# A change to a kernel

A Trainium2 kernel in Tile. Each change is traced through the code before it is run; then its result is given, and at the end why.

## The inputs

From the reference program:

~~~python
kernel_name = 'mk_macaron_d2_jaxref_r8_d034b1'
~~~

The reference program's inputs, by name, type and shape:

~~~text
L0_attn_x: float32 [8, 256, 128]
L0_attn_Wqkv: float32 [384, 128]
L0_attn_Wproj: float32 [128, 128]
L0_attn_bproj: float32 [128]
L0_ffn_norm_g: float32 [128]
L0_ffn_norm_b: float32 [128]
L0_ffn_slot_g: float32 [128]
L0_ffn_slot_b: float32 [128]
L0_ffn_scale: float32 [1]
L0_ffn_slot_embeds: float32 [16, 64, 128]
L0_ffn_Wg: float32 [16, 128, 256]
L0_ffn_bg: float32 [16, 256]
L0_ffn_Wu: float32 [16, 128, 256]
L0_ffn_bu: float32 [16, 256]
L0_ffn_Wd: float32 [16, 256, 128]
L0_ffn_bd: float32 [16, 128]
L1_attn_Wq: float32 [128, 128]
L1_attn_Wk: float32 [128, 128]
L1_attn_Wv: float32 [128, 128]
L1_attn_Wo: float32 [128, 128]
L1_attn_bo: float32 [128]
L1_attn_proj: float32 [16, 32, 8]
L1_ffn_w1_w: float32 [512, 128]
L1_ffn_w1_s: float32 [512]
L1_ffn_w2_w: float32 [512, 128]
L1_ffn_w2_s: float32 [512]
L1_ffn_h1_w: float32 [512, 512]
L1_ffn_h1_s: float32 [512]
L1_ffn_h2_w: float32 [512, 512]
L1_ffn_h2_s: float32 [512]
L1_ffn_w3_w: float32 [128, 512]
L1_ffn_w3_s: float32 [128]
~~~

## The kernel

This version passes the check below. Lines that stand in the diff are not repeated here, as marked.

~~~python
from contextlib import ExitStack
import concourse.bass as bass
import concourse.tile as tile
from concourse import mybir
from concourse.bass import ts
from concourse.masks import make_identity
from concourse._compat import with_exitstack
F32 = mybir.dt.float32
AF = mybir.ActivationFunctionType
ALU = mybir.AluOpType
AX = mybir.AxisListType
P = 128
@with_exitstack
# ... lines 14 to 49 stand in the diff
        if turn[0] % 2:
            nc.vector.tensor_copy(dst, src)
        else:
            nc.scalar.copy(dst, src)
    def load(name, shape, src=None, eng=nc.sync):
# ... lines 55 to 85 stand in the diff
    w1 = load("w1T", [P, NH])
    w2w = load("w2T", [P, NH])
    s1 = load("s1", [P, NO])
# ... lines 89 to 97 stand in the diff
    wv = load("WvT", [P, D])
    wo = load("WoT", [P, D])
    bo = load("bo", [P, D], i["bo"].partition_broadcast(P))
    proj = load("projT", [P, M])
    ident = const.tile([P, P], F32, tag="ident", name="ident")
    make_identity(nc, ident)
    def block_mask(n, value, name):
        w = P // n
        t = const.tile([P, n], F32, tag=name, name=name)
        nc.gpsimd.memset(t, value)
        nc.gpsimd.affine_select(
            out=t, in_=t, compare_op=ALU.is_ge, fill=0.0, base=0,
            pattern=[[-w, n]], channel_multiplier=1,
        )
        nc.gpsimd.affine_select(
            out=t, in_=t, compare_op=ALU.is_ge, fill=0.0, base=w - 1,
            pattern=[[w, n]], channel_multiplier=-1,
        )
        return t
    m16 = block_mask(H, 1.0, "m16")
# ... lines 118 to 164 stand in the diff
        proj.unsqueeze(1).to_broadcast([P, H, M]),
# ... lines 166 to 175 stand in the diff
            got = front(n)
            if before is not None:
# ... lines 178 to 521 stand in the diff
    from concourse.bass_utils import run_bass_kernel_spmd
    def get(name):
        return np.asarray(inputs[name])
    def columns(a):
# ... lines 526 to 540 stand in the diff
        **{k + "T": get("L1_attn_" + k).T for k in ("Wq", "Wk", "Wv", "Wo")},
        "bo": get("L1_attn_bo"),
        "projT": get("L1_attn_proj").transpose(0, 2, 1).reshape(P, -1),
        **{k + "T": get(f"L1_ffn_{k}_w").T for k in ("w1", "w2", "h1", "h2", "w3")},
        "s1": columns(get("L1_ffn_w1_s")),
        "s2": columns(get("L1_ffn_w2_s")),
        "hs1": columns(get("L1_ffn_h1_s")),
        "hs2": columns(get("L1_ffn_h2_s")),
        "s3": get("L1_ffn_w3_s"),
    }
    nc = bacc.Bacc("TRN2", target_bir_lowering=False, num_devices=1)
    arrays, aps = {}, {}
    for name, a in laid.items():
        a = np.ascontiguousarray(a)
        arrays[f"in_{name}"] = a
        aps[name] = nc.dram_tensor(
            f"in_{name}", a.shape, mybir.dt.from_np(a.dtype), kind="ExternalInput"
        ).ap()
    out = nc.dram_tensor("out_0", (8, 256, 128), F32, kind="ExternalOutput").ap()
    with tile.TileContext(nc) as tc:
        macaron_kernel(tc, aps, out)
    return run_bass_kernel_spmd(nc, [arrays], core_ids=[0]).results[0]["out_0"]
~~~

## The check

Each version is built for the chip and then run in the instruction-level simulator with its race detector on. The run must end, and the outputs must be finite and agree with the reference within bounds. A version can fail by a data race, a semaphore race, a deadlock, NaN or inf, wrong values, a read of memory that it has not written, or a refusal by the build. The simulator fills memory that was never written with NaN and refuses most reads of bytes that still belong to an earlier tile. Tile gives a tile its slot at its first write; tiles of one tag take their slots in the order in which the code first writes them, while other ready work may be reordered; a deadlock over slots is found when the kernel is built.

## Change 1, to the kernel above

~~~diff
--- before.py
+++ after.py
@@ -14,36 +14,38 @@
 def macaron_kernel(ctx: ExitStack, tc: tile.TileContext, i: dict, out: bass.AP):
     nc = tc.nc
     B, N, D = out.shape
-    G, BG = 2, 4
     TT = N // P
-    NT = BG * TT
+    NT = B * TT
     E, S, F = 16, 64, 256
     NS = E * S
     NJ = NS // P
     H, DK, M = 16, 8, 32
     NH = 512
     NO = NH // P
+    S1 = S + 1
+    NB = B // 2
     const = ctx.enter_context(tc.tile_pool(name="const", bufs=1))
-    xp = ctx.enter_context(tc.tile_pool(name="xp", bufs=1))
-    yp = ctx.enter_context(tc.tile_pool(name="yp", bufs=2))
+    yp = ctx.enter_context(tc.tile_pool(name="yp", bufs=5))
     ytp = ctx.enter_context(tc.tile_pool(name="ytp", bufs=3))
     b16 = ctx.enter_context(tc.tile_pool(name="b16", bufs=1))
-    b8 = ctx.enter_context(tc.tile_pool(name="b8", bufs=4))
-    w4 = ctx.enter_context(tc.tile_pool(name="w4", bufs=7))
-    w2 = ctx.enter_context(tc.tile_pool(name="w2", bufs=4))
+    b8 = ctx.enter_context(tc.tile_pool(name="b8", bufs=8))
+    w4 = ctx.enter_context(tc.tile_pool(name="w4", bufs=4))
+    wep = ctx.enter_context(tc.tile_pool(name="wep", bufs=3))
     sm = ctx.enter_context(tc.tile_pool(name="sm", bufs=4))
     psa = ctx.enter_context(tc.tile_pool(name="psa", bufs=3, space=bass.MemoryType.PSUM))
     psb = ctx.enter_context(tc.tile_pool(name="psb", bufs=2, space=bass.MemoryType.PSUM))
-    def pa(shape):
-        return psa.tile(shape, F32, tag="a", name="pa")
-    def pb(shape):
-        return psb.tile(shape, F32, tag="b", name="pb")
-    def t4(shape):
-        return w4.tile(shape, F32, tag="w4", name="t4")
-    def t2(shape):
-        return w2.tile(shape, F32, tag="w2", name="t2")
-    def t8(shape):
-        return b8.tile(shape, F32, tag="b8", name="t8")
+    def pa(shape, name="pa"):
+        return psa.tile(shape, F32, tag="a", name=name)
+    def pb(shape, name="pb"):
+        return psb.tile(shape, F32, tag="b", name=name)
+    def t4(shape, name="t4"):
+        return w4.tile(shape, F32, tag="w4", name=name)
+    def t4b(shape, name):
+        return w4.tile(shape, F32, tag="w4b", name=name, bufs=2)
+    def t8(shape, name="t8"):
+        return b8.tile(shape, F32, tag="b8", name=name)
+    def small(shape, name, bufs=None):
+        return sm.tile(shape, F32, tag=name, name=name, bufs=bufs)
     turn = [0]
     def evacuate(dst, src):
         turn[0] += 1
@@ -55,31 +57,23 @@
         t = const.tile(shape, F32, tag=name, name=name)
         eng.dma_start(t, i[name] if src is None else src)
         return t
-    xs = [xp.tile([P, NT, D], F32, tag=f"x{g}", name=f"x{g}") for g in range(G)]
+    x = const.tile([P, NT, D], F32, tag="x", name="x")
     xin = i["L0_attn_x"].rearrange("b (p t) d -> p b t d", t=TT)
     xout = out.rearrange("b (p t) d -> p b t d", t=TT)
-    def x_of(g):
-        return xs[g].rearrange("p (b t) d -> p b t d", t=TT)
-    nc.sync.dma_start(x_of(0), xin[:, 0:BG])
-    se_raw = t4([P, NJ, D])
+    def x_of(b, n=1):
+        return x[:, b * TT : (b + n) * TT, :].rearrange("p (b t) d -> p b t d", t=TT)
+    for q in range(4):
+        nc.sync.dma_start(x_of(2 * q, 2), xin[:, 2 * q : 2 * q + 2])
+    se_raw = t4([P, NJ, D], "se_raw")
     nc.scalar.dma_start(se_raw, i["slot_embeds"].rearrange("(j p) d -> p j d", p=P))
-    ng = load("norm_g", [P, 1])
-    nb = load("norm_b", [P, 1])
-    sg = load("slot_g", [P, 1])
-    sb = load("slot_b", [P, 1])
-    sc = load("scale", [P, 1], i["scale"].partition_broadcast(P))
-    nc.sync.dma_start(x_of(1), xin[:, BG : 2 * BG])
-    wg = const.tile([P, E, F], F32, tag="wg", name="wg")
-    wu = const.tile([P, E, F], F32, tag="wu", name="wu")
-    wd = const.tile([P, E, 2, D], F32, tag="wd", name="wd")
-    bg = load("bg", [P, E, 2], eng=nc.scalar)
-    bu = load("bu", [P, E, 2], eng=nc.scalar)
-    bd = load("bd", [P, E], eng=nc.scalar)
-    for q in range(4):
-        e4 = slice(4 * q, 4 * q + 4)
-        nc.sync.dma_start(wg[:, e4, :], i["Wg"][e4].rearrange("e d f -> d e f"))
-        nc.gpsimd.dma_start(wu[:, e4, :], i["Wu"][e4].rearrange("e d f -> d e f"))
-        nc.sync.dma_start(wd[:, e4], i["Wd"][e4].rearrange("e (c p) o -> p e c o", p=P))
+    sg = load("slot_g", [P, 1], eng=nc.scalar)
+    sb = load("slot_b", [P, 1], eng=nc.scalar)
+    sc = load("scale", [P, 1], i["scale"].partition_broadcast(P), eng=nc.scalar)
+    ng = load("norm_g", [P, 1], eng=nc.scalar)
+    nb = load("norm_b", [P, 1], eng=nc.scalar)
+    bg = load("bg", [P, E, 2], eng=nc.gpsimd)
+    bu = load("bu", [P, E, 2], eng=nc.gpsimd)
+    bd = load("bd", [P, E, D], i["bd"].partition_broadcast(P), eng=nc.gpsimd)
     wqkv = load("WqkvT", [P, 3 * D])
     wproj = load("WprojT", [P, D])
     bproj = load("bproj", [P, D], i["bproj"].partition_broadcast(P))
@@ -89,9 +83,7 @@
     s2 = load("s2", [P, NO])
     hs1 = load("hs1", [P, NO])
     hs2 = load("hs2", [P, NO])
-    h1w = load("h1T", [P, NO, NH], i["h1T"].rearrange("(k p) o -> p k o", p=P))
-    h2w = load("h2T", [P, NO, NH], i["h2T"].rearrange("(k p) o -> p k o", p=P))
-    w3 = load("w3T", [P, NO, D], i["w3T"].rearrange("(k p) o -> p k o", p=P))
+    w3s = load("w3T", [P, NO, D], i["w3T"].rearrange("(k p) o -> p k o", p=P))
     s3 = load("s3", [P, D], i["s3"].partition_broadcast(P))
     wq = load("WqT", [P, D])
     wk = load("WkT", [P, D])
@@ -118,47 +110,52 @@
     half16 = block_mask(H, 0.5, "half16")
     m4 = block_mask(4, 1.0, "m4")
     EPS = 1e-5
-    eps = const.tile([P, 1], F32, tag="eps", name="eps")
-    nc.gpsimd.memset(eps, EPS)
-    eps2 = const.tile([P, 1], F32, tag="eps2", name="eps2")
-    nc.gpsimd.memset(eps2, EPS * EPS)
-    def normalize(y, x, twice):
-        mv = sm.tile([P, NT, 2], F32, tag="mv", name="mv")
-        for t in range(NT):
-            st = sm.tile([P, 6], F32, tag="st", name="st")
+    power = const.tile([P, NJ], F32, tag="power", name="power")
+    nc.gpsimd.memset(power, -0.5)
+    def normalize(y, x, n, twice):
+        mv = small([P, n, 2], "mv")
+        for t in range(n):
+            st = small([P, 6], "st")
             nc.vector.bn_stats(st, x[:, t, :])
             nc.vector.bn_aggr(mv[:, t, :], st)
-        sd = sm.tile([P, NT], F32, tag="sd", name="sd")
-        if twice:
-            nc.scalar.activation(sd, mv[:, :, 1], AF.Sqrt, bias=eps2, scale=1.0 + EPS)
-        else:
-            nc.scalar.activation(sd, mv[:, :, 1], AF.Sqrt, bias=eps, scale=1.0)
-        rs = sm.tile([P, NT], F32, tag="rs", name="rs")
-        nc.vector.reciprocal(rs, sd)
-        for t in range(NT):
-            nc.vector.tensor_scalar(
+        rs = small([P, n], "rs")
+        nc.gpsimd.tensor_scalar(
+            rs, mv[:, :, 1], 1.0 + EPS if twice else 1.0, EPS * EPS if twice else EPS,
+            ALU.mult, ALU.add,
+        )
+        nc.gpsimd.tensor_tensor(rs, rs, power[:, 0:n], ALU.pow)
+        for t in range(n):
+            nc.gpsimd.tensor_scalar(
                 y[:, t, :], x[:, t, :], mv[:, t, 0:1], rs[:, t : t + 1], ALU.subtract, ALU.mult
             )
-    def transposed(y, half, finish):
-        pt = pb([P, 4, P])
-        for t in range(4):
-            nc.tensor.transpose(pt[:, t, :], y[:, 4 * half + t, :], ident)
-        yt = ytp.tile([P, 512], F32, tag="yt", name="yt")
+    def norm(tiles, twice):
+        n = len(tiles)
+        y = yp.tile([P, n, D], F32, tag="y", name="y")
+        normalize(y, x[:, tiles[0] : tiles[0] + n, :], n, twice)
+        return y
+    def transposed(y, n, finish):
+        pt = pb([P, n, P], "pty")
+        for t in range(n):
+            nc.tensor.transpose(pt[:, t, :], y[:, t, :], ident)
+        yt = ytp.tile([P, n * P], F32, tag="yt", name="yt")
         finish(yt, pt.rearrange("p t c -> p (t c)"))
         return yt
     gs = const.tile([P, 1], F32, tag="gs", name="gs")
     bs = const.tile([P, 1], F32, tag="bs", name="bs")
     nc.vector.tensor_mul(gs, sg, sc)
     nc.vector.tensor_mul(bs, sb, sc)
-    se_n = t4([P, NJ, D])
-    normalize(se_n, se_raw, False)
-    seT = const.tile([P, NS], F32, tag="seT", name="seT")
-    pse = pa([P, NJ, P])
+    se_n = t4([P, NJ, D], "se_n")
+    normalize(se_n, se_raw, NJ, False)
+    seT = [const.tile([P, NJ, 2, S], F32, tag=f"seT{k}", name=f"seT{k}") for k in range(2)]
+    pse = pa([P, NJ, P], "pse")
     for j in range(NJ):
         nc.tensor.transpose(pse[:, j, :], se_n[:, j, :], ident)
     nc.vector.tensor_scalar(
-        seT, pse.rearrange("p j c -> p (j c)"), gs, bs, ALU.mult, ALU.add
+        seT[0].rearrange("p j k s -> p (j k s)"), pse.rearrange("p j c -> p (j c)"),
+        gs, bs, ALU.mult, ALU.add,
     )
+    for k in range(2):
+        nc.gpsimd.tensor_copy(seT[1][:, :, k, :], seT[0][:, :, 1 - k, :])
     pbd = const.tile([P, H, M], F32, tag="pbd", name="pbd")
     nc.gpsimd.tensor_tensor(
         pbd,
@@ -166,10 +163,8 @@
         m16.unsqueeze(2).to_broadcast([P, H, M]),
         ALU.mult,
     )
-    s3h = const.tile([P, D], F32, tag="s3h", name="s3h")
-    nc.gpsimd.tensor_scalar(s3h, s3, 0.5, None, ALU.mult)
-    w3s = const.tile([P, NO, D], F32, tag="w3s", name="w3s")
-    nc.gpsimd.tensor_tensor(w3s, w3, s3h.unsqueeze(1).to_broadcast([P, NO, D]), ALU.mult)
+    nc.gpsimd.tensor_scalar(s3, s3, 0.5, None, ALU.mult)
+    nc.gpsimd.tensor_tensor(w3s, w3s, s3.unsqueeze(1).to_broadcast([P, NO, D]), ALU.mult)
     def pipelined(items, front, back):
         before = None
         for n in items:
@@ -178,344 +173,354 @@
                 back(*before)
             before = (n, got)
         back(*before)
-    def moe(g, y):
-        x = xs[g]
+    def dispatch(b, y, slots):
         def affine(dst, src):
             nc.vector.tensor_scalar(dst, src, ng, nb, ALU.mult, ALU.add)
-        yt = [transposed(y, half, affine) for half in range(2)]
-        slots = b16.tile([P, NJ, BG, 2, S], F32, tag="slots", name="slots")
-        comb = [t8([P, NJ, N]) for _ in range(BG)]
-        rsum = sm.tile([P, NT], F32, tag="rsum", name="rsum", bufs=2)
-        ssum = sm.tile([P, NT], F32, tag="ssum", name="ssum", bufs=2)
-        def keys(b):
-            return yt[b // 2][:, (b % 2) * N : (b % 2 + 1) * N]
-        def combine_front(b, t):
-            pl = pa([P, NS])
-            for h in range(2):
-                nc.tensor.matmul(
-                    pl[:, ts(h, 512)], keys(b)[:, ts(t, P)], seT[:, ts(h, 512)],
-                    start=True, stop=True,
-                )
-            mx = sm.tile([P, 1], F32, tag="mx", name="mx")
+        yt = transposed(y, TT, affine)
+        se = seT[b % 2].rearrange("p j k s -> p j (k s)")
+        comb = t8([P, NJ, N], "comb")
+        for h in range(2):
+            pl = pa([P, 4, N], "pl")
+            for j in range(4):
+                nc.tensor.matmul(pl[:, j, :], se[:, 4 * h + j, :], yt, start=True, stop=True)
+            raw = comb[:, 4 * h : 4 * h + 4, :]
+            nc.scalar.copy(raw, pl)
+            mx = small([P, 4], "mx")
             nc.vector.tensor_reduce(mx, pl, AX.X, ALU.max, negate=True)
-            ex = t4([P, NS])
-            n = b * TT + t
-            nc.scalar.activation(ex, pl, AF.Exp, bias=mx, accum_out=ssum[:, n : n + 1])
-            return ex
-        def combine_back(b, t, ex):
-            pt = pa([P, NJ, P])
-            for j in range(NJ):
-                nc.tensor.transpose(pt[:, j, :], ex[:, ts(j, P)], ident)
-            for h in range(2):
-                evacuate(comb[b][:, ts(h, 4), ts(t, P)], pt[:, ts(h, 4), :])
-        def dispatch_front(b, h):
-            pl = pa([P, 4, N])
-            for j in range(4):
-                nc.tensor.matmul(
-                    pl[:, j, :], seT[:, ts(4 * h + j, P)], keys(b), start=True, stop=True
-                )
-            mx = sm.tile([P, 4], F32, tag="mx4", name="mx4")
-            nc.vector.tensor_reduce(mx, pl, AX.X, ALU.max, negate=True)
-            ex = t4([P, 4, N])
-            su = sm.tile([P, 4], F32, tag="su4", name="su4")
+            ex = t4([P, 4, N], "ex")
+            su = small([P, 4], "su")
             for j in range(4):
                 nc.scalar.activation(
-                    ex[:, j, :], pl[:, j, :], AF.Exp,
+                    ex[:, j, :], raw[:, j, :], AF.Exp,
                     bias=mx[:, j : j + 1], accum_out=su[:, j : j + 1],
                 )
-            rs = sm.tile([P, 4], F32, tag="rs4", name="rs4")
+            rs = small([P, 4], "rsu")
             nc.vector.reciprocal(rs, su)
             nc.gpsimd.tensor_tensor(ex, ex, rs.unsqueeze(2).to_broadcast([P, 4, N]), ALU.mult)
-            return ex
-        def dispatch_back(b, h, ex):
-            pt = pa([P, TT, 4, P])
+            pt = pa([P, TT, 4, P], "pt")
+            dm = t4b([P, TT, 4 * P], "dm")
             for t in range(TT):
                 for j in range(4):
                     nc.tensor.transpose(pt[:, t, j, :], ex[:, j, ts(t, P)], ident)
-            dm = t4([P, TT, 4 * P])
+                evacuate(dm[:, t, :], pt[:, t].rearrange("p j c -> p (j c)"))
+            po = pb([P, 4, 2, S], "pos")
             for t in range(TT):
-                evacuate(dm[:, t, :], pt[:, t].rearrange("p j c -> p (j c)"))
-            po = pb([P, 4, P])
-            for t in range(TT):
-                nc.tensor.matmul(
-                    po.rearrange("p j s -> p (j s)"), y[:, b * TT + t, :], dm[:, t, :],
+                nc.tensor.matmul(
+                    po.rearrange("p j k s -> p (j k s)"), y[:, t, :], dm[:, t, :],
                     start=(t == 0), stop=(t == TT - 1),
                 )
+            blocks = slice(1, 3) if b % 2 else slice(0, 4, 3)
             nc.vector.tensor_scalar(
-                slots[:, 4 * h : 4 * h + 4, b].rearrange("p j k s -> p j (k s)"), po, ng, nb,
-                ALU.mult, ALU.add,
-            )
-        steps = []
-        for b in range(BG):
-            for k in range(2):
-                steps += [(dispatch_front, dispatch_back, b, k), (combine_front, combine_back, b, k)]
-        pipelined(steps, lambda s: s[0](*s[2:]), lambda s, ex: s[1](*s[2:], ex))
-        nc.vector.reciprocal(rsum, ssum)
-        nc.vector.tensor_scalar_mul(rsum, rsum, 0.5)
-        def expert_front(e):
-            pe = pa([P, 2, 2, BG * S])
-            rhs = slots[:, e // 2, :, e % 2, :]
-            for k, w in enumerate((wg, wu)):
+                slots[:, 4 * h : 4 * h + 4, b // 2, blocks, 0:S], po, ng, nb, ALU.mult, ALU.add
+            )
+        pm = small([P, N], "pm", bufs=2)
+        nc.vector.tensor_reduce(pm, comb.rearrange("p j n -> p n j"), AX.X, ALU.max)
+        pt = pb([P, TT, P], "ptm")
+        for t in range(TT):
+            nc.tensor.transpose(pt[:, t, :], pm[:, ts(t, P)], ident)
+        mn = small([P, TT], "mn")
+        nc.vector.tensor_reduce(mn, pt, AX.X, ALU.max)
+        pbc = pb([P, N], "pbc")
+        for t in range(TT):
+            nc.tensor.matmul(
+                pbc[:, ts(t, P)], mn[:, t : t + 1].to_broadcast([P, P]), ident,
+                start=True, stop=True,
+            )
+        mb = small([P, N], "mb", bufs=2)
+        nc.scalar.copy(mb, pbc)
+        for h in range(2):
+            raw = comb[:, 4 * h : 4 * h + 4, :]
+            nc.gpsimd.tensor_tensor(
+                raw, raw, mb.unsqueeze(1).to_broadcast([P, 4, N]), ALU.subtract
+            )
+            nc.scalar.activation(raw, raw, AF.Exp)
+        return comb
+    def experts(slots):
+        eo = slots.rearrange("p j a k s -> p j (a k s)").rearrange(
+            "p j (b n) -> p j b n", n=2 * S1
+        )
+        def front(e):
+            we = wep.tile([P, 6 * P], F32, tag="we", name="we")
+            nc.sync.dma_start(we, i["We"][e])
+            rhs = slots[:, e // 2, :, e % 2 :: 2, 0:S]
+            ht = t4([P, 2, B * S], "ht")
+            for c in range(2):
+                pe = pa([P, 2, B * S], "pe")
+                for k in range(2):
+                    nc.tensor.matmul(
+                        pe[:, k, :], we[:, ts(2 * k + c, P)], rhs, start=True, stop=True
+                    )
+                ga = w4.tile([P, B * S], F32, tag="ga", name="ga", bufs=3)
+                nc.scalar.activation(ga, pe[:, 0, :], AF.Gelu, bias=bg[:, e, c : c + 1])
+                nc.vector.scalar_tensor_tensor(
+                    ht[:, c, :], pe[:, 1, :], bu[:, e, c : c + 1], ga, ALU.add, ALU.mult
+                )
+            return we, ht
+        def back(e, got):
+            we, ht = got
+            j, k = e // 2, e % 2
+            po = pb([P, NB, P], "poe")
+            for q in range(NB):
                 for c in range(2):
                     nc.tensor.matmul(
-                        pe[:, k, c, :], w[:, e, ts(c, P)], rhs, start=True, stop=True
+                        po[:, q, :], ht[:, c, ts(q, P)], we[:, ts(4 + c, P)],
+                        start=(c == 0), stop=(c == 1),
                     )
-            ga = t2([P, 2, BG * S])
-            ht = t2([P, 2, BG * S])
-            for c in range(2):
-                nc.scalar.activation(ga[:, c, :], pe[:, 0, c, :], AF.Gelu, bias=bg[:, e, c : c + 1])
-                nc.vector.scalar_tensor_tensor(
-                    ht[:, c, :], pe[:, 1, c, :], bu[:, e, c : c + 1], ga[:, c, :], ALU.add, ALU.mult
-                )
-            return ht
-        def expert_back(e, ht):
-            po = pb([P, BG * S])
-            for c in range(2):
-                nc.tensor.matmul(po, wd[:, e, c, :], ht[:, c, :], start=(c == 0), stop=(c == 1))
-            nc.vector.tensor_scalar(
-                slots[:, e // 2, :, e % 2, :], po.rearrange("p (b s) -> p b s", b=BG),
-                bd[:, e : e + 1], None, ALU.add,
-            )
-        pipelined(range(E), expert_front, expert_back)
-        def out_front(b):
-            pt = pa([P, NJ, P])
+            for u in range(2):
+                rows = slice(u * S, (u + 1) * S)
+                nc.vector.tensor_tensor(
+                    eo[rows, j, (u ^ k) :: 2, 0:D], po[rows],
+                    bd[rows, e, :].unsqueeze(1).to_broadcast([S, NB, D]), ALU.add,
+                )
+            if k:
+                nc.gpsimd.memset(eo[:, j, :, D : D + 1], 2.0)
+        pipelined(range(E), front, back)
+        return eo
+    def combine(b, comb, eo):
+        po = pb([P, TT, 256], "poc")
+        for t in range(TT):
             for j in range(NJ):
-                nc.tensor.transpose(
-                    pt[:, j, :], slots[:, j, b].rearrange("p k s -> p (k s)"), ident
-                )
-            eo = t4([P, NJ, D])
-            for h in range(2):
-                evacuate(eo[:, ts(h, 4), :], pt[:, ts(h, 4), :])
-            return eo
-        def out_back(b, eo):
-            for t in range(TT):
-                n = b * TT + t
-                po = pb([P, D])
-                for j in range(NJ):
-                    nc.tensor.matmul(
-                        po, comb[b][:, j, ts(t, P)], eo[:, j, :],
-                        start=(j == 0), stop=(j == NJ - 1),
-                    )
-                nc.vector.scalar_tensor_tensor(
-                    x[:, n, :], po, rsum[:, n : n + 1], x[:, n, :], ALU.mult, ALU.add
-                )
-        pipelined(range(BG), out_front, out_back)
-    def plus_bias(x, bias):
-        nc.gpsimd.tensor_tensor(x, x, bias.unsqueeze(1).to_broadcast([P, NT, D]), ALU.add)
-    def project(x, b, ot, w):
-        po = pb([P, TT, D])
+                nc.tensor.matmul(
+                    po[:, t, 0 : D + 1], comb[:, j, ts(t, P)], eo[:, j, b, 0 : D + 1],
+                    start=(j == 0), stop=(j == NJ - 1),
+                )
+        rc = small([P, TT], "rc")
+        nc.vector.reciprocal(rc, po[:, :, D])
+        for t in range(TT):
+            n = b * TT + t
+            nc.vector.scalar_tensor_tensor(
+                x[:, n, :], po[:, t, 0:D], rc[:, t : t + 1], x[:, n, :], ALU.mult, ALU.add
+            )
+    def tiles(b, n=1):
+        return list(range(b * TT, (b + n) * TT))
+    def plus_bias(b, bias):
+        xb = x[:, ts(b, TT), :]
+        nc.gpsimd.tensor_tensor(xb, xb, bias.unsqueeze(1).to_broadcast([P, TT, D]), ALU.add)
+    def project(b, ot, w):
+        po = pb([P, TT, D], "pop")
         for t in range(TT):
             nc.tensor.matmul(po[:, t, :], ot[:, ts(t, P)], w, start=True, stop=True)
         xb = x[:, ts(b, TT), :]
         nc.vector.tensor_tensor(xb, po, xb, ALU.add)
-    def linear_attention(g, y):
-        x = xs[g]
-        yt = [transposed(y, half, evacuate) for half in range(2)]
-        plus_bias(x, bproj)
-        def features(b):
-            keys = yt[b // 2][:, (b % 2) * N : (b % 2 + 1) * N]
-            pq = pa([P, 2, 512])
-            kv = pq[:, 0, :].rearrange("p (k t c) -> p k t c", k=2, t=TT)
+    def linear_front(b, y):
+        yt = transposed(y, TT, evacuate)
+        plus_bias(b, bproj)
+        pq = pa([P, 2, 512], "pq")
+        kv = pq[:, 0, :].rearrange("p (k t c) -> p k t c", k=2, t=TT)
+        for t in range(TT):
+            nc.tensor.matmul(
+                kv[:, :, t, :], yt[:, ts(t, P)], wqkv[:, D : 3 * D], start=True, stop=True
+            )
+        nc.tensor.matmul(pq[:, 1, 0:N], wqkv[:, 0:D], yt, start=True, stop=True)
+        kq = t4([P, 2, 2, N], "kq")
+        nc.vector.tensor_scalar(kq[:, :, 1, :], pq[:, :, 0:N], 0.0, None, ALU.min)
+        nc.scalar.activation(kq[:, :, 1, :], kq[:, :, 1, :], AF.Exp)
+        nc.vector.scalar_tensor_tensor(
+            kq[:, :, 0, :], pq[:, :, 0:N], 0.0, kq[:, :, 1, :], ALU.max, ALU.add
+        )
+        v1 = small([P, TT, D + 1], "vl", bufs=2)
+        nc.scalar.copy(v1[:, :, 0:D], kv[:, 1])
+        nc.gpsimd.memset(v1[:, :, D : D + 1], 1.0)
+        return kq, v1
+    def linear_back(b, got):
+        kq, v1 = got
+        pk = pb([P, D + 1], "pk")
+        for t in range(TT):
+            nc.tensor.matmul(
+                pk, kq[:, 0, 0, ts(t, P)], v1[:, t, :], start=(t == 0), stop=(t == TT - 1)
+            )
+        kv = small([P, D + H], "kvl", bufs=2)
+        nc.vector.tensor_tensor(
+            kv[:, 0:D].rearrange("p (h d) -> p h d", h=H),
+            pk[:, 0:D].rearrange("p (h d) -> p h d", h=H),
+            m16.unsqueeze(2).to_broadcast([P, H, DK]), ALU.mult,
+        )
+        nc.vector.tensor_scalar(kv[:, D : D + H], m16, pk[:, D : D + 1], None, ALU.mult)
+        po = pb([P, TT, 256], "pol")
+        for t in range(TT):
+            nc.tensor.matmul(
+                po[:, t, 0 : D + H], kq[:, 1, 0, ts(t, P)], kv, start=True, stop=True
+            )
+        project(b, divided(po, D, H, 1e-6), wproj)
+    def divided(po, at, n, eps):
+        rd = small([P, TT, n], "rd")
+        nc.vector.tensor_scalar(rd, po[:, :, at : at + n], eps, None, ALU.add)
+        nc.vector.reciprocal(rd, rd)
+        oh = small([P, TT, D], "oh", bufs=2)
+        nc.vector.tensor_tensor(
+            oh.rearrange("p t (h d) -> p t h d", h=n),
+            po[:, :, 0:D].rearrange("p t (h d) -> p t h d", h=n),
+            rd.unsqueeze(3).to_broadcast([P, TT, n, D // n]), ALU.mult,
+        )
+        pt = pb([P, TT, P], "pto")
+        for t in range(TT):
+            nc.tensor.transpose(pt[:, t, :], oh[:, t, :], ident)
+        ot = small([P, N], "ot", bufs=2)
+        evacuate(ot, pt.rearrange("p t c -> p (t c)"))
+        return ot
+    def glu_in(y):
+        yt = transposed(y, 4, evacuate)
+        h0 = t8([P, NO, 512], "h0")
+        for o in range(NO):
+            ph = pa([P, 2, 512], "ph")
+            nc.tensor.matmul(ph[:, 0, :], w1[:, ts(o, P)], yt, start=True, stop=True)
+            nc.tensor.matmul(ph[:, 1, :], w2w[:, ts(o, P)], yt, start=True, stop=True)
+            si = w4.tile([P, 512], F32, tag="ga", name="si", bufs=3)
+            nc.scalar.activation(si, ph[:, 0, :], AF.Silu, scale=s1[:, o : o + 1])
+            nc.vector.scalar_tensor_tensor(
+                h0[:, o, :], ph[:, 1, :], s2[:, o : o + 1], si, ALU.mult, ALU.mult
+            )
+        return h0
+    def hidden(h, w, s):
+        to = t8([P, NO, 512], "h")
+        for o in range(NO):
+            ph = pa([P, 512], "ph1")
+            for c in range(NO):
+                nc.tensor.matmul(
+                    ph, w[:, c, ts(o, P)], h[:, c, :], start=(c == 0), stop=(c == NO - 1)
+                )
+            nc.scalar.activation(to[:, o, :], ph, AF.Gelu, scale=s[:, o : o + 1])
+        return to
+    def glu_out(k, h):
+        po = pb([P, 4, D], "pog")
+        for t in range(4):
+            for c in range(NO):
+                nc.tensor.matmul(
+                    po[:, t, :], h[:, c, ts(t, P)], w3s[:, c, :],
+                    start=(c == 0), stop=(c == NO - 1),
+                )
+        xk = x[:, 4 * k : 4 * k + 4, :]
+        nc.vector.tensor_tensor(xk, po, xk, ALU.add)
+    def favor_front(b, y):
+        yt = transposed(y, TT, evacuate)
+        plus_bias(b, bo)
+        pq = pa([P, 2, 2, N], "pq")
+        nc.tensor.matmul(pq[:, 0, 0, :], wq, yt, start=True, stop=True)
+        nc.tensor.matmul(pq[:, 0, 1, :], wk, yt, start=True, stop=True)
+        for t in range(TT):
+            nc.tensor.matmul(
+                pq[:, 1, 0, ts(t, P)], yt[:, ts(t, P)], wv, start=True, stop=True
+            )
+        qk = t4b([P, 2, 2, N], "qk")
+        nc.scalar.activation(qk[:, 0], pq[:, 0], AF.Copy, scale=DK ** -0.5)
+        nc.gpsimd.tensor_tensor(qk[:, 1], qk[:, 0], qk[:, 0], ALU.mult)
+        v1 = small([P, TT, 4, M + 1], "v1", bufs=2)
+        for t in range(TT):
+            nc.vector.tensor_copy(
+                v1[:, t, :, 0:M], pq[:, 1, 0, ts(t, P)].rearrange("p (c d) -> p c d", c=4)
+            )
+        nc.gpsimd.memset(v1[:, :, :, M : M + 1], 1.0)
+        phi = [t4([P, TT, 512], "phi") for _ in range(2)]
+        for k in (1, 0):
             for t in range(TT):
-                nc.tensor.matmul(
-                    kv[:, :, t, :], keys[:, ts(t, P)], wqkv[:, D : 3 * D], start=True, stop=True
-                )
-            nc.tensor.matmul(pq[:, 1, 0:N], wqkv[:, 0:D], keys, start=True, stop=True)
-            kq = t4([P, 2, 512])
-            low = t2([P, 2, N])
-            nc.vector.tensor_scalar(low, pq[:, :, 0:N], 0.0, None, ALU.min)
-            nc.scalar.activation(low, low, AF.Exp)
-            nc.vector.scalar_tensor_tensor(
-                kq[:, :, 0:N], pq[:, :, 0:N], 0.0, low, ALU.max, ALU.add
-            )
-            v1 = sm.tile([P, TT, D + 1], F32, tag="v1", name="v1")
-            nc.scalar.copy(v1[:, :, 0:D], kv[:, 1])
-            nc.gpsimd.memset(v1[:, :, D : D + 1], 1.0)
-            return kq, v1
-        def sums(b, kq, v1):
-            pk = pb([P, D + 1])
+                pw = pa([P, 2, 512], "pw")
+                nc.tensor.matmul(
+                    pw[:, 0, :], qk[:, 0, k, ts(t, P)], pbd.rearrange("p h m -> p (h m)"),
+                    start=True, stop=True,
+                )
+                nc.tensor.matmul(
+                    pw[:, 1, 0:H], qk[:, 1, k, ts(t, P)], half16, start=True, stop=True
+                )
+                xw = pw[:, 0, :].rearrange("p (h m) -> p h m", h=H)
+                mx = small([P, H], "mx16")
+                nc.vector.tensor_reduce(mx, xw, AX.X, ALU.max)
+                nc.vector.tensor_tensor(mx, pw[:, 1, 0:H], mx, ALU.add)
+                u = phi[k][:, t, :]
+                nc.vector.tensor_tensor(
+                    u.rearrange("p (h m) -> p h m", h=H), xw,
+                    mx.unsqueeze(2).to_broadcast([P, H, M]), ALU.subtract,
+                )
+                nc.scalar.activation(u, u, AF.Exp)
+                nc.gpsimd.tensor_scalar(u, u, 1e-6, None, ALU.add)
+        return v1, phi
+    def favor_back(b, got):
+        v1, phi = got
+        pk = pb([P, 4, M + 1], "pkf")
+        for c in range(4):
             for t in range(TT):
                 nc.tensor.matmul(
-                    pk, kq[:, 0, ts(t, P)], v1[:, t, :], start=(t == 0), stop=(t == TT - 1)
-                )
-            m = m16.unsqueeze(2).to_broadcast([P, H, DK])
-            nc.vector.tensor_tensor(
-                kq[:, 0, N : N + D].rearrange("p (h d) -> p h d", h=H),
-                pk[:, 0:D].rearrange("p (h d) -> p h d", h=H), m, ALU.mult,
-            )
-            nc.vector.tensor_scalar(
-                kq[:, 0, N + D : N + 2 * D].rearrange("p (h d) -> p h d", h=H),
-                m, pk[:, D : D + 1], None, ALU.mult,
-            )
-        def divide(b, kq):
-            pn = pb([P, 2, N])
-            for k in range(2):
-                nc.tensor.matmul(
-                    pn[:, k, :], kq[:, 0, N + k * D : N + (k + 1) * D], kq[:, 1, 0:N],
-                    start=True, stop=True,
-                )
-            den = t2([P, N])
-            nc.vector.tensor_scalar(den, pn[:, 1, :], 1e-6, None, ALU.add)
-            nc.vector.reciprocal(den, den)
-            nc.vector.tensor_tensor(kq[:, 1, N : 2 * N], pn[:, 0, :], den, ALU.mult)
-        got = [features(b) for b in range(BG)]
-        for b in range(BG):
-            sums(b, *got[b])
-        for b in range(BG):
-            divide(b, got[b][0])
-        for b in range(BG):
-            project(x, b, got[b][0][:, 1, N : 2 * N], wproj)
-    def glu(g, y):
-        x = xs[g]
-        yt = [transposed(y, half, evacuate) for half in range(2)]
-        h0 = [t8([P, NO, 512]) for _ in range(2)]
-        for k in range(2):
-            for o in range(NO):
-                ph = pa([P, 2, 512])
-                nc.tensor.matmul(ph[:, 0, :], w1[:, ts(o, P)], yt[k], start=True, stop=True)
-                nc.tensor.matmul(ph[:, 1, :], w2w[:, ts(o, P)], yt[k], start=True, stop=True)
-                si = t2([P, 512])
-                nc.scalar.activation(si, ph[:, 0, :], AF.Silu, scale=s1[:, o : o + 1])
-                nc.vector.scalar_tensor_tensor(
-                    h0[k][:, o, :], ph[:, 1, :], s2[:, o : o + 1], si, ALU.mult, ALU.mult
-                )
-        def hidden(h, w, s):
-            to = t8([P, NO, 512])
-            for o in range(NO):
-                ph = pa([P, 512])
-                for c in range(NO):
-                    nc.tensor.matmul(
-                        ph, w[:, c, ts(o, P)], h[:, c, :], start=(c == 0), stop=(c == NO - 1)
-                    )
-                nc.scalar.activation(to[:, o, :], ph, AF.Gelu, scale=s[:, o : o + 1])
-            return to
-        h1 = [hidden(h, h1w, hs1) for h in h0]
-        h2 = [hidden(h, h2w, hs2) for h in h1]
-        for k in range(2):
-            po = pb([P, 4, D])
-            for t in range(4):
-                for c in range(NO):
-                    nc.tensor.matmul(
-                        po[:, t, :], h2[k][:, c, ts(t, P)], w3s[:, c, :],
-                        start=(c == 0), stop=(c == NO - 1),
-                    )
-            xk = x[:, 4 * k : 4 * k + 4, :]
-            nc.vector.tensor_tensor(xk, po, xk, ALU.add)
-    def favor_attention(g, y):
-        x = xs[g]
-        yt = [transposed(y, half, evacuate) for half in range(2)]
-        plus_bias(x, bo)
-        def heads(b):
-            keys = yt[b // 2][:, (b % 2) * N : (b % 2 + 1) * N]
-            pq = pa([P, 2, 2, N])
-            nc.tensor.matmul(pq[:, 0, 0, :], wq, keys, start=True, stop=True)
-            nc.tensor.matmul(pq[:, 0, 1, :], wk, keys, start=True, stop=True)
-            for t in range(TT):
-                nc.tensor.matmul(
-                    pq[:, 1, 0, ts(t, P)], keys[:, ts(t, P)], wv, start=True, stop=True
-                )
-            qk = t4([P, 2, 2, N])
-            nc.scalar.activation(qk[:, 0], pq[:, 0], AF.Copy, scale=DK ** -0.5)
-            nc.gpsimd.tensor_tensor(qk[:, 1], qk[:, 0], qk[:, 0], ALU.mult)
-            v1 = sm.tile([P, TT, 4, M + 1], F32, tag="v1", name="v1")
-            for t in range(TT):
-                nc.vector.tensor_copy(
-                    v1[:, t, :, 0:M], pq[:, 1, 0, ts(t, P)].rearrange("p (c d) -> p c d", c=4)
-                )
-            nc.gpsimd.memset(v1[:, :, :, M : M + 1], 1.0)
-            return qk, v1
-        def phi_front(step):
-            qk, v1, phi, k, t = step
-            pw = pa([P, 2, 512])
-            nc.tensor.matmul(
-                pw[:, 0, :], qk[:, 0, k, ts(t, P)], pbd.rearrange("p h m -> p (h m)"),
-                start=True, stop=True,
-            )
-            nc.tensor.matmul(
-                pw[:, 1, 0:H], qk[:, 1, k, ts(t, P)], half16, start=True, stop=True
-            )
-            xw = pw[:, 0, :].rearrange("p (h m) -> p h m", h=H)
-            mx = sm.tile([P, H], F32, tag="mx16", name="mx16")
-            nc.vector.tensor_reduce(mx, xw, AX.X, ALU.max)
-            nc.vector.tensor_tensor(mx, pw[:, 1, 0:H], mx, ALU.add)
-            u = phi[k][:, t, :]
-            nc.vector.tensor_tensor(
-                u.rearrange("p (h m) -> p h m", h=H), xw,
-                mx.unsqueeze(2).to_broadcast([P, H, M]), ALU.subtract,
-            )
-            nc.scalar.activation(u, u, AF.Exp)
-            nc.gpsimd.tensor_scalar(u, u, 1e-6, None, ALU.add)
-        def sums(v1, phi):
-            pk = pb([P, 4, M + 1])
+                    pk[:, c, :], phi[1][:, t, ts(c, P)], v1[:, t, c, :],
+                    start=(t == 0), stop=(t == TT - 1),
+                )
+        kv = small([P, 4, M + 4], "kv", bufs=2)
+        nc.vector.tensor_tensor(
+            kv[:, :, 0:M].rearrange("p c (j d) -> p c j d", j=4),
+            pk[:, :, 0:M].rearrange("p c (j d) -> p c j d", j=4),
+            m4.unsqueeze(1).unsqueeze(3).to_broadcast([P, 4, 4, DK]), ALU.mult,
+        )
+        nc.vector.tensor_tensor(
+            kv[:, :, M : M + 4], pk[:, :, M : M + 1].to_broadcast([P, 4, 4]),
+            m4.unsqueeze(1).to_broadcast([P, 4, 4]), ALU.mult,
+        )
+        pt = pa([P, TT, 4, P], "ptq")
+        qt = t4b([P, TT, 4, P], "qt")
+        for t in range(TT):
             for c in range(4):
-                for t in range(TT):
-                    nc.tensor.matmul(
-                        pk[:, c, :], phi[1][:, t, ts(c, P)], v1[:, t, c, :],
-                        start=(t == 0), stop=(t == TT - 1),
-                    )
-            kv = sm.tile([P, 4, M + 4], F32, tag="kv", name="kv")
+                nc.tensor.transpose(pt[:, t, c, :], phi[0][:, t, ts(c, P)], ident)
+            evacuate(qt[:, t], pt[:, t])
+        po = pb([P, TT, 4, M + 4], "pof")
+        for t in range(TT):
             for c in range(4):
-                nc.vector.tensor_tensor(
-                    kv[:, c, 0:M].rearrange("p (j d) -> p j d", j=4),
-                    pk[:, c, 0:M].rearrange("p (j d) -> p j d", j=4),
-                    m4.unsqueeze(2).to_broadcast([P, 4, DK]), ALU.mult,
-                )
-                nc.vector.tensor_scalar(kv[:, c, M : M + 4], m4, pk[:, c, M : M + 1], None, ALU.mult)
-            pt = pa([P, TT, 4, P])
-            qt = t4([P, TT, 4, P])
-            for t in range(TT):
-                for c in range(4):
-                    nc.tensor.transpose(pt[:, t, c, :], phi[0][:, t, ts(c, P)], ident)
-                evacuate(qt[:, t], pt[:, t])
-            return kv, qt
-        def divide(kv, qt):
-            po = pb([P, TT, 4, M + 4])
-            for t in range(TT):
-                for c in range(4):
-                    nc.tensor.matmul(
-                        po[:, t, c, :], qt[:, t, c, :], kv[:, c, :], start=True, stop=True
-                    )
-            rd = sm.tile([P, TT * 4, 4], F32, tag="rd", name="rd")
-            pof = po.rearrange("p t c n -> p (t c) n")
-            nc.vector.tensor_scalar(rd, pof[:, :, M : M + 4], 1e-6 * M, None, ALU.add)
-            nc.vector.reciprocal(rd, rd)
-            oh = sm.tile([P, TT * 4, M], F32, tag="oh", name="oh", bufs=2)
-            nc.vector.tensor_tensor(
-                oh.rearrange("p c (j d) -> p c j d", j=4),
-                pof[:, :, 0:M].rearrange("p c (j d) -> p c j d", j=4),
-                rd.unsqueeze(3).to_broadcast([P, TT * 4, 4, DK]), ALU.mult,
-            )
-            pt = pb([P, TT, P])
-            for t in range(TT):
-                nc.tensor.transpose(
-                    pt[:, t, :], oh[:, 4 * t : 4 * t + 4, :].rearrange("p c d -> p (c d)"), ident
-                )
-            ot = sm.tile([P, N], F32, tag="ot", name="ot", bufs=2)
-            evacuate(ot, pt.rearrange("p t c -> p (t c)"))
-            return ot
-        def front(b):
-            qk, v1 = heads(b)
-            phi = [t4([P, TT, 512]) for _ in range(2)]
-            for k in (1, 0):
-                for t in range(TT):
-                    phi_front((qk, v1, phi, k, t))
-            return v1, phi
-        def back(b, got):
-            project(x, b, divide(*sums(*got)), wo)
-        pipelined(range(BG), front, back)
-    layers = [moe, linear_attention, moe, glu, favor_attention, glu]
-    def norm(n, g):
-        y = yp.tile([P, NT, D], F32, tag="y", name="y")
-        normalize(y, xs[g], layers[n] is moe)
-        return y
-    ys = [norm(0, g) for g in range(G)]
-    for n, layer in enumerate(layers):
-        for g in range(G):
-            layer(g, ys[g])
-            if n + 1 < len(layers):
-                ys[g] = norm(n + 1, g)
-            else:
-                nc.sync.dma_start(xout[:, g * BG : (g + 1) * BG], x_of(g))
+                nc.tensor.matmul(
+                    po[:, t, c, :], qt[:, t, c, :], kv[:, c, :], start=True, stop=True
+                )
+        rd = small([P, TT * 4, 4], "rdf")
+        pof = po.rearrange("p t c n -> p (t c) n")
+        nc.vector.tensor_scalar(rd, pof[:, :, M : M + 4], 1e-6 * M, None, ALU.add)
+        nc.vector.reciprocal(rd, rd)
+        oh = small([P, TT, D], "oh", bufs=2)
+        nc.vector.tensor_tensor(
+            oh.rearrange("p t (c j d) -> p (t c) j d", c=4, j=4),
+            pof[:, :, 0:M].rearrange("p c (j d) -> p c j d", j=4),
+            rd.unsqueeze(3).to_broadcast([P, TT * 4, 4, DK]), ALU.mult,
+        )
+        pt2 = pb([P, TT, P], "pto")
+        for t in range(TT):
+            nc.tensor.transpose(pt2[:, t, :], oh[:, t, :], ident)
+        ot = small([P, N], "ot", bufs=2)
+        evacuate(ot, pt2.rearrange("p t c -> p (t c)"))
+        project(b, ot, wo)
+    def moe(y_of, after):
+        slots = b16.tile([P, NJ, NB, 4, S1], F32, tag="slots", name="slots")
+        combs = []
+        pipelined(range(B), y_of, lambda b, y: combs.append(dispatch(b, y, slots)))
+        eo = experts(slots)
+        for b in range(B):
+            combine(b, combs[b], eo)
+            after(b)
+    waiting = []
+    def y_moe(b):
+        return norm(tiles(b), True)
+    def then_linear(b):
+        waiting.append((b, linear_front(b, norm(tiles(b), False))))
+        if len(waiting) > 1:
+            linear_done()
+    def linear_done():
+        b, got = waiting.pop(0)
+        linear_back(b, got)
+    moe(y_moe, then_linear)
+    linear_done()
+    h1w, h2w = [], []
+    def then_glu(b):
+        if b == 0:
+            for w, name in ((h1w, "h1T"), (h2w, "h2T")):
+                t = t8([P, NO, NH], name)
+                nc.sync.dma_start(t, i[name].rearrange("(k p) o -> p k o", p=P))
+                w.append(t)
+    moe(y_moe, then_glu)
+    def glu(after):
+        for q in range(2):
+            ks = (2 * q, 2 * q + 1)
+            ys = [norm(tiles(2 * k, 2), False) for k in ks]
+            h = [glu_in(y) for y in ys]
+            h = [hidden(a, h1w[0], hs1) for a in h]
+            h = [hidden(a, h2w[0], hs2) for a in h]
+            for k, a in zip(ks, h):
+                glu_out(k, a)
+                after(k)
+    glu(lambda k: None)
+    pipelined(range(B), lambda b: favor_front(b, norm(tiles(b), False)), favor_back)
+    glu(lambda k: nc.sync.dma_start(xout[:, 2 * k : 2 * k + 2], x_of(2 * k, 2)))
 def kernel(**inputs):
     import numpy as np
     import concourse.bacc as bacc
@@ -526,15 +531,23 @@
         a = a.reshape(*a.shape[:-1], -1, P)
         return np.moveaxis(a, -1, 0)
     f0 = "L0_ffn_"
+    wd = get(f0 + "Wd")
     laid = {
         "L0_attn_x": get("L0_attn_x"),
         "slot_embeds": get(f0 + "slot_embeds").reshape(-1, P),
         **{k: get(f0 + k).reshape(P, 1) for k in ("norm_g", "norm_b", "slot_g", "slot_b")},
         "scale": get(f0 + "scale"),
-        **{k: get(f0 + k) for k in ("Wg", "Wu", "Wd")},
+        "We": np.concatenate(
+            [
+                get(f0 + "Wg"),
+                get(f0 + "Wu"),
+                wd.reshape(wd.shape[0], 2, P, P).transpose(0, 2, 1, 3).reshape(-1, P, 2 * P),
+            ],
+            axis=2,
+        ),
         "bg": columns(get(f0 + "bg")),
         "bu": columns(get(f0 + "bu")),
-        "bd": get(f0 + "bd").T,
+        "bd": get(f0 + "bd"),
         "WqkvT": get("L0_attn_Wqkv").T,
         "WprojT": get("L0_attn_Wproj").T,
         "bproj": get("L0_attn_bproj"),
~~~

### Trace

1. The hunks, in order.
 - Pools: `xp` and `w2` go. `yp` becomes 5, `b8` 8, `w4` 4 plus tags `w4b` (2) and `ga` (3). `wep` (3) is new, and names are given to tiles.
 - Loads: one `x` [P,16,128]. `bd` becomes [P,16,128]. Expert weights stream through `We`, and `h1T`/`h2T` leave `const`.
 - Normalize: Sqrt and reciprocal become a GpSimd `ALU.pow`. `seT` becomes two tiles, the second with halves swapped.
 - MoE: `slots` [P,8,4,4,65], reused in place as `eo`. The combine softmax uses a per-token maximum, and a column of 2.0 carries the denominator.
 - Linear attention, glu and favor become per-batch or per-pair pieces.
 - Host: `We` is concatenated and `bd` is no longer transposed.

2. SBUF space, in bytes per partition, each tile rounded to 32.
 - `const`: x 8192; five [P,1] loads 160; bg and bu 256; bd 8192; wqkv 1536; wproj and bproj 1024; w1 and w2 4096; four scales 128; w3 2048; s3 512; wq to wo 2048; bo 512; proj 128; ident 512; masks 160; power 32; gs and bs 64; seT 8192; pbd 2048. Sum 39840.
 - yp 5×2048 = 10240; ytp 6144; slots 8320×4 = 33280; b8 8×8192 = 65536; w4 16384 + 8192 + 6144 = 30720; wep 3×3072 = 9216.
 - `sm`: mv 256, seven small tags 896, pm and mb 4096, vl 2112, kvl 1152, rd 512, oh and ot 4096, v1 2112, mx16 256, rdf 512, kv 1152. Sum 17152.
 - Total 212128. The Trainium skill's SBUF page gives 224 KiB minus 16 KiB of scratch, about 208 KiB. It fits with about 700 bytes over, a thin margin.

3. PSUM. `psa` holds 3 tiles of at most 4096 bytes, 6 banks. `psb` holds 2 tiles; the largest, among them `poe` [4,128], `poc` and `pol` [2,256], are 2048 bytes each. Eight banks in all, and every matmul output stays in one bank: `po[:, 1, 0:129]` starts at byte 1024 and ends inside 2048.

4. Does one group's start clear another's partial sum? The skill's PSUM page says a first matmul clears bits, not data, across its bank. In `combine` the loop is `for t` outside and `for j` inside, so group t=0 is finished before t=1 starts. `poe` runs q outside c, and `pkf` runs c outside t. No two accumulating groups are open together in a bank.

5. Block placement. Even b writes blocks `slice(0, 4, 3)` = 0 and 3; odd b writes `slice(1, 3)` = 1 and 2. For odd b, `seT[1][:, :, k, :]` copies half 1-k, so block 1 holds parity 1 and block 2 parity 0. Expert parity 0 reads blocks 0,2 (even b, odd b); parity 1 reads 1,3 (odd b, even b). That gives 4×2×64 = 512 columns, matching `pe[:, k, :]`. Pad element 64 of each block is not read, because the read ends at `0:S`.

6. Expert outputs. `po[:, q, :]` rows 0–63 are the first block, 64–127 the second. With k=0, u=0 the target is `(u ^ k) :: 2` = even b; with k=1, u=0 it is odd b. So odd b has parity 1 in rows 0–63, the order in which its swapped `se` put the slots into `comb`. Both halves of each b are filled after the two experts of a j.

7. Does the in-place write destroy a later input? `eo[0:64, j, 2q, 0:128]` from expert 0 covers block 0 and elements 0–62 of block 1, which expert 1 still needs. `pipelined` runs `got = front(n)` before `back(*before)`, so front(1) reads first and Tile orders the overwrite after that read. For e=2, j has changed. At the tail front(15) precedes back(14). Column 128 is element 63 of block 1, set to 2.0 only in the odd back. Thus `combine` reads columns 0:129, all written, and column 129 is never read.

8. Operands there: output, `po` and `bd[rows]` all start at partition 0 or 64, one PSUM and one SBUF tensor on VectorE. The `memset` of 2.0 is GpSimd on SBUF. `We` chunks: 0,1 Wg; 2,3 Wu; 4,5 Wd with partition = f within c. `ht[:, c, ts(q, P)]` as the stationary operand gives [slot, o], as `bd`'s new layout needs.

9. Combine softmax. `pm` is the maximum over j per slot partition; its transposes put tokens on partitions, and the reduction gives `mn` [P,2]. A matmul of broadcast `mn` with `ident` gives `mn[n]` on every partition. `pm` reads `comb` before the in-place subtraction. Each token's largest exponential is 1, so its sum is at least 1. The denominator is 2·sum, replacing the removed factor 0.5. No zero division arises.

10. Normalize: `rs` = (var·(1+EPS)+EPS²)^-0.5 or (var+EPS)^-0.5, the old formulas; `power` has 8 columns and n is at most 8. All operands lie in SBUF, as GpSimd needs. The Trainium skill does not say whether its `tensor_tensor` takes pow; no printed line speaks against it.

11. Slots of `b8`: eight `comb` tiles fill it. In the second MoE, `h1T` takes the slot that `combine(0)` frees and `h2T` the one that `combine(1)` frees; neither combine needs those weights. Six slots remain: two h0, two h1, two h2 per q. No cycle follows.

12. Slots of `w4`: favor has two `phi` per front, and front(b+1) precedes back(b), so four are live in four slots. back(b) asks only `w4b`, where the last readers of the earlier `qk` and `qt` come before it in the code. `vl`, `v1` and `kq` reach two live at most, and front(b+2) comes after back(b). `slots` of the second MoE waits for all first combines, which do not wait for it. Could `psb` starve? Each helper reads its tile out before the next step, for instance `oh` before `pto`.

13. Attention shapes. `kv[:, D : D + H]` is m16 times the key sum; `divided` takes 16 denominators at column 128. In favor, `(t c)` merges in `oh` (128 = 4×32) and in `pof` (144 = 4×36). Each `plus_bias` follows the norm in the code's order, so Tile keeps that write behind the reads of `x`.

14. Final stores: `x_of(2 * k, 2)` covers tiles 4k to 4k+3, exactly those `glu_out(k)` updated. `w3s` and `s3` are scaled in place before use.

15. No fault was found. The riskiest new access is the overwrite of `slots` by `eo`, closed by `got = front(n)` preceding `back(*before)`. Leftover doubts are the margin of about 700 bytes and pow on GpSimd, either of which would show as a build refusal. The forecast is that it passes.

Verdict before the run: it passes the check (chance of passing: 77 in 100).

### Result

The version passed the check.

## Why change 1 passed

A near version deadlocked:

~~~text
DeadlockException: Deadlock detected!
Tile we_2922 (needed by I-2923, InstDMACopy from kernel.py::244) is waiting for a slot of tag 'we' (without tag= or offset=, a tile's tag is its name) of pool 'wep' (bufs=3); all of that tag's slots are held by we_2854, we_2869, we_2895.
Tile y_1960 (needed by I-1971, InstTensorScalarPtr from kernel.py::128) is waiting for a slot of tag 'y' (without tag= or offset=, a tile's tag is its name) of pool 'yp' (bufs=5); all of that tag's slots are held by y_1578, y_1665, y_1752, y_1839, y_1926.
If the tiles on a line above must be live at the same time, raise bufs= for their tag or give some of them another tag.
[cut]
~~~

From that version to this one (the hunks that bear on the fault; one other is left out):

~~~diff
--- before.py
+++ after.py
@@ -481,14 +481,15 @@
         evacuate(ot, pt2.rearrange("p t c -> p (t c)"))
         project(b, ot, wo)
-    def moe(ys, after):
+    def moe(y_of, after):
         slots = b16.tile([P, NJ, NB, 4, S1], F32, tag="slots", name="slots")
-        combs = [dispatch(b, ys[b], slots) for b in range(B)]
+        combs = []
+        pipelined(range(B), y_of, lambda b, y: combs.append(dispatch(b, y, slots)))
         eo = experts(slots)
         for b in range(B):
             combine(b, combs[b], eo)
             after(b)
-    ys = [norm(tiles(b), True) for b in range(B)]
     waiting = []
-    nexts = {}
+    def y_moe(b):
+        return norm(tiles(b), True)
     def then_linear(b):
         waiting.append((b, linear_front(b, norm(tiles(b), False))))
@@ -498,6 +499,5 @@
         b, got = waiting.pop(0)
         linear_back(b, got)
-        nexts[b] = norm(tiles(b), True)
-    moe(ys, then_linear)
+    moe(y_moe, then_linear)
     linear_done()
     h1w, h2w = [], []
@@ -508,11 +508,10 @@
                 nc.sync.dma_start(t, i[name].rearrange("(k p) o -> p k o", p=P))
                 w.append(t)
-        if b % 2:
-            nexts[b // 2] = norm(tiles(b - 1, 2), False)
-    moe([nexts[b] for b in range(B)], then_glu)
-    def glu(ys, after):
+    moe(y_moe, then_glu)
+    def glu(after):
         for q in range(2):
             ks = (2 * q, 2 * q + 1)
-            h = [glu_in(ys[k]) for k in ks]
+            ys = [norm(tiles(2 * k, 2), False) for k in ks]
+            h = [glu_in(y) for y in ys]
             h = [hidden(a, h1w[0], hs1) for a in h]
             h = [hidden(a, h2w[0], hs2) for a in h]
~~~

The easiest place to break is tag `y`: pool `yp` has `bufs=5`, while eight batches pass through each layer. The printed version makes each normalized tile just before its reader. `pipelined(range(B), y_of, ...)` keeps two alive in a MoE, and `linear_front(b, norm(tiles(b), False))` uses its tile up at once.

The near version added `nexts[b] = norm(tiles(b), True)` to `linear_done`, during the first MoE's combines, for use by the second MoE's dispatches. The message fits: the five holders `y_1578` to `y_1926` stand 87 apart, one per batch, and `y_1960` comes 34 later. Tiles and instructions share one numbering: a two-tile `norm` takes 13 numbers and a `combine` 21, which makes the 34. So the holders are `nexts[0]` to `nexts[4]`, and the waiter is the linear norm of batch 6.

Those holders are freed by second dispatches, which read them through their own `pty` tiles of PSUM tag `b`. In code order these come after batch 6's `pty`, which needs `y_1960`, so the circle closes. The only `slots` tile, which the second dispatches write, also waits for the first MoE's last combine, number 7, whose `poc` follows batch 6's `pty` in tag `b`. The `we` line is likely downstream: second-MoE weights prefetched and held by experts waiting for `slots`.

The deciding rule comes from the text of the check above and the message: tiles of a tag are first written in code order, and a slot returns only after its readers.

The trace in hindsight. The forecast was right. Step 12 came nearest: it noted that the second `slots` waits for all first combines and that nothing in those combines waits for it. Yet no step counted live `y` tiles, although step 1 listed `yp` as 5; that is the count the near version broke. The pass settles, for build and simulator, the doubts of step 15: the margin of about 700 bytes and `ALU.pow` on GpSimd. How either behaves on a chip is not run.

To carry over. When tiles are normalized early for a later layer, count the live tiles of that tag against `bufs`, and check whether their readers wait for work that the code places after the next allocation of the tag.
